# A change to a kernel

A Trainium2 kernel in Tile for eight cores. Each change is traced through the code before it is run; then its result is given, and at the end why.

## The inputs

From the reference program:

~~~python
kernel_name = 'mk_flamingo_gated_d1_seqx_r4_3bbf6c'
~~~

The reference program's inputs, by name, type and shape, before any split over the cores:

~~~text
x: bfloat16 [16, 256, 256]
ctx_1024: bfloat16 [16, 256, 256]
g_xattn: bfloat16 [1]
g_ffn: bfloat16 [1]
L0_xattn_Wq: bfloat16 [256, 256]
L0_xattn_bq: bfloat16 [256]
L0_xattn_Wk: bfloat16 [256, 256]
L0_xattn_bk: bfloat16 [256]
L0_xattn_Wv: bfloat16 [256, 256]
L0_xattn_bv: bfloat16 [256]
L0_xattn_Wo: bfloat16 [256, 256]
L0_xattn_bo: bfloat16 [256]
L0_ffn_w_router: bfloat16 [256, 8]
L0_ffn_w1: bfloat16 [8, 256, 512]
L0_ffn_w3: bfloat16 [8, 256, 512]
L0_ffn_w2: bfloat16 [8, 512, 256]
L0_ffn_ws1: bfloat16 [256, 512]
L0_ffn_ws3: bfloat16 [256, 512]
L0_ffn_ws2: bfloat16 [512, 256]
~~~

## The kernel

This version passes the check below.

~~~python
from concourse import mybir
import concourse.bass as bass
dt = mybir.dt
AF = mybir.ActivationFunctionType
ALU = mybir.AluOpType
AX = mybir.AxisListType
BF, F32 = dt.bfloat16, dt.float32
CAP = 96.0
UNSAFE_SQ = (4.0 * 60.0) ** 2
def input_shard_spec():
    ax = ("core_a", "core_b", "hbm")
    return {"x": (ax, None, None), "ctx_1024": (ax, None, None)}
def kernel(tc, ins, outs):
    nc = tc.nc
    x, ctx, out = ins["x"], ins["ctx_1024"], outs[0]
    w = {k[3:]: v for k, v in ins.items() if k.startswith("L0_")}
    with (
        tc.sbuf_pool(name="cst", bufs=1) as C,
        tc.sbuf_pool(name="wk", bufs=3) as W,
        tc.psum_pool(name="ps2", bufs=2) as P2,
        tc.psum_pool(name="ps3", bufs=3) as P3,
        tc.psum_pool(name="ps1", bufs=1) as P1,
    ):
        ones = C.tile([128, 128], BF, name="ones")
        nc.vector.memset(ones[:], 1.0)
        zrow = C.tile([128, 512], BF, name="zrow")
        nc.vector.memset(zrow[:], 0.0)
        ident = C.tile([128, 128], BF, name="ident")
        nc.gpsimd.affine_select(out=ident[:], in_=ones[:], compare_op=ALU.is_equal, fill=0.0, base=0,
                                pattern=[[-1, 128]], channel_multiplier=1)
        mhalf = C.tile([128, 2], F32, name="mhalf")
        nc.vector.memset(mhalf[:], -0.5)
        wn = {nm: C.tile([128, 2, 256], BF, name=nm + "_n") for nm in ("Wk", "Wq", "Wv", "Wo")}
        x_sb = C.tile([128, 2, 2, 256], BF, name="x_sb")
        c_sb = C.tile([128, 2, 2, 256], BF, name="c_sb")
        def ldw(eng, nm):
            eng.dma_start(out=wn[nm][:], in_=w["xattn_" + nm][:, :].rearrange("(t p) d -> p t d", p=128))
        def ldc(eng, b):
            eng.dma_start(out=c_sb[:, b], in_=ctx[b].rearrange("(t p) d -> p t d", p=128))
        def ldx(eng, g):
            eng.dma_start(out=x_sb[:, g], in_=x[:, g * 128:(g + 1) * 128, :].rearrange("b p d -> p b d"))
        bqr = C.tile([1, 256], BF, name="bqr")
        bvb = C.tile([128, 256], BF, name="bvb")
        bob = C.tile([128, 256], BF, name="bob")
        gx = C.tile([128, 2], BF, name="gx")
        wr = C.tile([128, 2, 8], BF, name="wr")
        ldx(nc.sync, 0)
        ldc(nc.scalar, 0)
        ldw(nc.sync, "Wk")
        ldw(nc.scalar, "Wq")
        warm = C.tile([128, 2], F32, name="warm")
        nc.scalar.activation(warm[:], mhalf[:], AF.Exp)
        nc.sync.dma_start(out=bqr[:], in_=w["xattn_bq"][None, :])
        ldw(nc.sync, "Wv")
        nc.sync.dma_start(out=bvb[:], in_=w["xattn_bv"][None, :].to_broadcast([128, 256]))
        ldc(nc.sync, 1)
        ldx(nc.sync, 1)
        nc.sync.dma_start(out=gx[:, 0:1], in_=ins["g_xattn"][None, :].to_broadcast([128, 1]))
        nc.sync.dma_start(out=gx[:, 1:2], in_=ins["g_ffn"][None, :].to_broadcast([128, 1]))
        ldw(nc.sync, "Wo")
        nc.sync.dma_start(out=bob[:], in_=w["xattn_bo"][None, :].to_broadcast([128, 256]))
        nc.sync.dma_start(out=wr[:], in_=w["ffn_w_router"][:, :].rearrange("(k p) e -> p k e", p=128))
        ws1 = C.tile([128, 2, 512], BF, name="ws1")
        ws3 = C.tile([128, 2, 512], BF, name="ws3")
        ws2 = C.tile([128, 4, 256], BF, name="ws2")
        nc.sync.dma_start(out=ws1[:], in_=w["ffn_ws1"][:, :].rearrange("(k p) h -> p k h", p=128))
        nc.sync.dma_start(out=ws3[:], in_=w["ffn_ws3"][:, :].rearrange("(k p) h -> p k h", p=128))
        nc.sync.dma_start(out=ws2[:], in_=w["ffn_ws2"][:, :].rearrange("(k p) d -> p k d", p=128))
        w1 = C.tile([128, 8, 2, 512], BF, name="w1")
        w3 = C.tile([128, 8, 2, 512], BF, name="w3")
        w2 = C.tile([128, 8, 4, 256], BF, name="w2")
        for e in range(8):
            nc.sync.dma_start(out=w1[:, e], in_=w["ffn_w1"][e].rearrange("(k p) h -> p k h", p=128))
            nc.sync.dma_start(out=w3[:, e], in_=w["ffn_w3"][e].rearrange("(k p) h -> p k h", p=128))
            nc.sync.dma_start(out=w2[:, e], in_=w["ffn_w2"][e].rearrange("(k p) d -> p k d", p=128))
        pm = P1.tile([128, 512], F32, name="pm", tag="o")
        def warm_pe(n, cols=512):
            for _ in range(n):
                nc.tensor.matmul(pm[:, 0:cols], ones[:], zrow[:, 0:cols], start=True, stop=True)
        warm_pe(6)
        V = C.tile([128, 2, 2, 16, 17], BF, name="V")
        nc.gpsimd.memset(V[:, :, :, :, 16:17], 1.0)
        hb = C.tile([128, 8], BF, name="hb")
        with nc.allow_low_precision("sums of zeros and a single one"):
            nc.vector.tensor_reduce(hb[:], ident[:].rearrange("p (j d) -> p j d", d=16), axis=AX.X, op=ALU.add)
        mcol = C.tile([128, 2], F32, name="mcol")
        nc.vector.tensor_reduce(mcol[:], hb[:].rearrange("p (i r) -> p r i", r=2), axis=AX.X, op=ALU.add)
        ltri = C.tile([128, 128], BF, name="ltri")
        nc.gpsimd.affine_select(out=ltri[:], in_=ones[:], compare_op=ALU.is_gt, fill=0.0, base=0,
                                pattern=[[1, 128]], channel_multiplier=-1)
        iota1 = C.tile([128, 128], BF, name="iota1")
        nc.gpsimd.iota(iota1[:], pattern=[[1, 128]], base=1, channel_multiplier=0, allow_small_or_imprecise_dtypes=True)
        bcol = C.tile([128, 2], F32, name="bcol")
        tg = C.tile([128, 2], F32, name="tg")
        def tr(dst, src):
            nc.tensor.transpose(dst, src, ident[:])
        def copy(eng, dst, src):
            if eng == "a":
                nc.scalar.copy(dst, src)
            else:
                nc.vector.tensor_copy(dst, src)
        def wT(nm, eng, scale=None, P=P3, tag="m"):
            t = C.tile([128, 2, 256], BF, name=nm + "_T")
            pt = P.tile([128, 2, 2, 128], BF, name="pt", tag=tag)
            for k in range(2):
                for r in range(2):
                    tr(pt[:, k, r, :], wn[nm][:, r, k * 128:(k + 1) * 128])
            if scale is not None:
                nc.vector.tensor_scalar(t[:], pt[:].rearrange("p k r f -> p k (r f)"), scale, None, ALU.mult)
            else:
                copy(eng, t[:], pt[:].rearrange("p k r f -> p k (r f)"))
            return t
        def transT(srcs, dst, eng):
            pt = P3.tile([128, 2, 2, 128], BF, name="pt", tag="m")
            for i, s in enumerate(srcs):
                for k in range(2):
                    tr(pt[:, k, i, :], s[:, k * 128:(k + 1) * 128])
            copy(eng, dst, pt[:].rearrange("p k r f -> p k (r f)"))
        def layernorm(src, dst, eng=None):
            n = src.shape[1]
            st = W.tile([128, n, 6], F32, name="st", tag="st")
            mv = W.tile([128, n, 2], F32, name="mv", tag="mv")
            for i in range(n):
                nc.vector.bn_stats(st[:, i, :], src[:, i, :])
                nc.vector.bn_aggr(mv[:, i, :], st[:, i, :])
            ve = W.tile([128, n], F32, name="ve", tag="ve")
            nc.vector.tensor_scalar(ve[:], mv[:, :, 1], 1e-5, None, ALU.add)
            rs = W.tile([128, n], F32, name="rs", tag="rs")
            nc.gpsimd.tensor_tensor(rs[:], ve[:], mhalf[:, 0:n], ALU.pow)
            for i in range(n):
                (eng or nc.vector).tensor_scalar(dst[:, i, :], src[:, i, :], mv[:, i, 0:1], rs[:, i:i + 1], ALU.subtract, ALU.mult)
        kT = C.tile([128, 2, 2, 256], BF, name="kT")
        qr = C.tile([128, 2, 2, 256], BF, name="qr")
        qT = C.tile([128, 2, 2, 2, 2, 128], BF, name="qT")
        xn = C.tile([128, 2, 2, 256], BF, name="xn")
        cT = C.tile([128, 2, 2, 256], BF, name="cT")
        xnT = C.tile([128, 2, 2, 256], BF, name="xnT")
        def kproj(b, h, eng):
            pp = P3.tile([128, 256], F32, name="pp", tag="m")
            for k in range(2):
                nc.tensor.matmul(pp[:], wkT[:, k, h * 128:(h + 1) * 128], cT[:, b, k, :], start=k == 0, stop=k == 1)
            copy(eng, kT[:, b, h], pp[:])
        def vproj(b):
            pp = P3.tile([128, 2, 256], F32, name="pp", tag="m")
            for t in range(2):
                for k in range(2):
                    nc.tensor.matmul(pp[:, t, :], cT[:, b, k, t * 128:(t + 1) * 128], wvT[:, k, :], start=k == 0, stop=k == 1)
            for t in range(2):
                nc.vector.tensor_tensor(V[:, b, t, :, 0:16], pp[:, t].rearrange("p (h d) -> p h d", d=16),
                                        bvb[:].rearrange("p (h d) -> p h d", d=16), ALU.add)
        def xtrans(g, bs, eng):
            n = len(bs)
            pt = P3.tile([128, 2, n * 128], BF, name="pt", tag="m")
            for i, b in enumerate(bs):
                for k in range(2):
                    tr(pt[:, k, i * 128:(i + 1) * 128], xn[:, g, b, k * 128:(k + 1) * 128])
            copy(eng, xnT[:, g, :, bs[0] * 128:(bs[0] + n) * 128], pt[:])
        def qproj(g, bs, h, eng):
            n = len(bs) * 128
            cols = slice(bs[0] * 128, bs[0] * 128 + n)
            pp = P3.tile([128, n], F32, name="pp", tag="m")
            for k in range(2):
                nc.tensor.matmul(pp[:], wqT[:, k, h * 128:(h + 1) * 128], xnT[:, g, k, cols], start=k == 0, stop=k == 1)
            if eng == "a":
                nc.scalar.activation(qr[:, g, h, cols], pp[:], AF.Identity, bias=bcol[:, h:h + 1])
            else:
                nc.vector.tensor_scalar(qr[:, g, h, cols], pp[:], bcol[:, h:h + 1], None, ALU.add)
            for par in range(2):
                nc.vector.tensor_scalar(qT[:, g, par, h].rearrange("p b t -> p (b t)")[:, cols], qr[:, g, h, cols],
                                        mcol[:, par:par + 1], None, ALU.mult)
        x2 = C.tile([128, 2, 2, 256], F32, name="x2")
        xb = C.tile([128, 2, 2, 256], F32, name="xb")
        xn2 = C.tile([128, 2, 2, 256], BF, name="xn2")
        xn2T = C.tile([128, 2, 2, 256], BF, name="xn2T")
        pos, pTs = {}, {}
        def S(j):
            g, b, h, ip = j // 8, (j // 4) % 2, (j // 2) % 2, 2 * (j % 2)
            ps = P2.tile([128, 2, 2, 2, 128], F32, name="ps", tag="s")
            for kc in range(2):
                for i in range(2):
                    r = 32 * (ip + i)
                    nc.tensor.matmul(ps[:, i, kc], kT[r:r + 32, b, h, kc * 128:(kc + 1) * 128],
                                     qT[r:r + 32, g, :, h, b, :], start=True, stop=True)
            pT = W.tile([128, 2, 2, 2, 128], BF, name="pT", tag="pT", bufs=4)
            nc.scalar.activation(pT[:], ps[:], AF.Exp, scale=0.25)
            pTs[j] = pT
        def PV(j):
            b, h, ip = (j // 4) % 2, (j // 2) % 2, 2 * (j % 2)
            if j % 4 == 0:
                pos[j // 4] = P1.tile([128, 16, 17], F32, name="po", tag="o")
            po, pT = pos[j // 4], pTs[j]
            for i in range(2):
                for par in range(2):
                    hd = h * 8 + 2 * (ip + i) + par
                    for kc in range(2):
                        nc.tensor.matmul(po[:, hd, :], pT[:, i, kc, par, :], V[:, b, kc, hd, :], start=kc == 0, stop=kc == 1)
        ons, oTs = {}, {}
        def norm(u):
            po = pos[u]
            rec = W.tile([128, 16], F32, name="rec", tag="rec")
            nc.vector.reciprocal(rec[:], po[:, :, 16])
            on = W.tile([128, 256], BF, name="on", tag="on")
            nc.vector.tensor_tensor(on[:].rearrange("p (h d) -> p h d", d=16), po[:, :, 0:16],
                                    rec[:].unsqueeze(2).to_broadcast([128, 16, 16]), ALU.mult)
            ons[u] = on
        def post1a(u):
            g, b = u // 2, u % 2
            on = ons[u]
            pt = P3.tile([128, 256], BF, name="pt", tag="m")
            for k in range(2):
                tr(pt[:, k * 128:(k + 1) * 128], on[:, k * 128:(k + 1) * 128])
            oT = W.tile([128, 256], BF, name="oT", tag="oT")
            nc.vector.tensor_copy(oT[:], pt[:])
            oTs[u] = oT
        def post1b(u):
            g, b = u // 2, u % 2
            oT = oTs[u]
            pw = P3.tile([128, 256], F32, name="pw", tag="m")
            for k in range(2):
                nc.tensor.matmul(pw[:], oT[:, k * 128:(k + 1) * 128], woT[:, k, :], start=k == 0, stop=k == 1)
            nc.vector.tensor_tensor(x2[:, g, b, :], pw[:], xb[:, g, b, :], ALU.add)
            layernorm(x2[:, g, b:b + 1, :], xn2[:, g, b:b + 1, :])
        lgs = [C.tile([128, 2, 8], F32, name=f"lg{g}") for g in range(2)]
        def post2(u):
            g, b = u // 2, u % 2
            pt2 = P3.tile([128, 2, 128], BF, name="pt2", tag="m")
            for k in range(2):
                tr(pt2[:, k, :], xn2[:, g, b, k * 128:(k + 1) * 128])
            nc.vector.tensor_copy(xn2T[:, g, :, b * 128:(b + 1) * 128], pt2[:])
            pl = P3.tile([128, 8], F32, name="pl", tag="m")
            for k in range(2):
                nc.tensor.matmul(pl[:], xn2T[:, g, k, b * 128:(b + 1) * 128], wr[:, k, :], start=k == 0, stop=k == 1)
            nc.vector.tensor_copy(lgs[g][:, b, :], pl[:])
        M = C.tile([128, 2, 2, 8], BF, name="M")
        cwb = C.tile([128, 2, 2, 8], BF, name="cwb")
        rks = [C.tile([128, 2, 8], F32, name=f"rk{g}") for g in range(2)]
        cw2 = C.tile([128, 2, 2, 8], F32, name="cw2")
        csort = C.tile([128, 2, 8], F32, name="csort")
        ctop = C.tile([128, 2, 8], F32, name="ctop")
        code = C.tile([1, 2], dt.int32, name="code")
        codes = [None, None]
        frac8 = C.tile([128, 8], F32, name="frac8")
        nc.gpsimd.iota(frac8[:], pattern=[[1, 8]], base=0, channel_multiplier=0, allow_small_or_imprecise_dtypes=True)
        unsafe = C.tile([1, 1], F32, name="unsafe")
        def bounds():
            sqk = C.tile([128, 2, 2, 256], BF, name="sqk")
            sqq = C.tile([128, 2, 2, 256], BF, name="sqq")
            for b in range(2):
                nc.gpsimd.tensor_tensor(sqk[:, b], kT[:, b], kT[:, b], ALU.mult)
            for g in range(2):
                nc.gpsimd.tensor_tensor(sqq[:, g], qr[:, g], qr[:, g], ALU.mult)
            pb = P3.tile([128, 2, 8, 8], F32, name="pb", tag="m")
            for i, sq in enumerate((sqk, sqq)):
                for j in range(8):
                    nc.tensor.matmul(pb[:, i, j, :], sq[:, j // 4, (j // 2) % 2, (j % 2) * 128:(j % 2 + 1) * 128], hb[:], start=True, stop=True)
            mk = W.tile([128, 2], BF, name="mk", tag="mk")
            nc.vector.tensor_reduce(mk[:], pb[:].rearrange("p i j h -> p i (j h)"), axis=AX.X, op=ALU.max)
            pk = P3.tile([1, 2, 128], F32, name="pk", tag="m")
            for i in range(2):
                nc.tensor.matmul(pk[:, i, :], mk[:, i:i + 1], ident[:], start=True, stop=True)
            kk = W.tile([1, 2], F32, name="kk", tag="kk")
            nc.vector.tensor_reduce(kk[:], pk[:], axis=AX.X, op=ALU.max)
            nc.vector.tensor_scalar(unsafe[:], kk[:, 0:1], kk[:, 1:2], UNSAFE_SQ, ALU.mult, ALU.is_gt)
            nc.vector.tensor_scalar(unsafe[:], unsafe[:], 4.0, None, ALU.mult)
        def flags(g):
            pn = P3.tile([128, 8], F32, name="pn", tag="m")
            for b in range(2):
                nc.tensor.matmul(pn[:], ones[:], M[:, g, b, :], start=b == 0, stop=b == 1)
            nc.vector.scalar_tensor_tensor(csort[:, g], frac8[:], 1.0 / 16.0, pn[:], ALU.mult, ALU.add)
            cf = W.tile([1, 9], F32, name="cf", tag="cf")
            nc.vector.tensor_scalar(cf[:, 0:8], csort[0:1, g], CAP + 0.75, None, ALU.is_gt)
            nc.vector.tensor_copy(cf[:, 8:9], unsafe[:])
            cs = W.tile([1, 1], F32, name="cs", tag="cs")
            nc.vector.tensor_reduce(cs[:], cf[:], axis=AX.X, op=ALU.add)
            nc.vector.tensor_copy(code[:, g:g + 1], cs[:])
            codes[g] = nc.values_load(code[0:1, g:g + 1], min_val=0, max_val=12)
        def overflow(g, i):
            nc.vector.max(ctop[:, g], csort[:, g])
            sel = W.tile([128, 8], F32, name="sel", tag="sel")
            nc.vector.tensor_scalar(sel[:], csort[:, g], ctop[:, g, i:i + 1], None, ALU.is_equal)
            tmp = W.tile([128, 2, 8], F32, name="tmp", tag="tmp")
            ei = W.tile([128, 1], F32, name="ei", tag="ei")
            nc.vector.tensor_tensor(tmp[:, 0], sel[:], frac8[:], ALU.mult)
            nc.vector.tensor_reduce(ei[:], tmp[:, 0], axis=AX.X, op=ALU.add)
            eint = W.tile([1, 1], dt.int32, name="eint", tag="eint")
            nc.vector.tensor_copy(eint[:], ei[0:1, :])
            e = nc.tensor.value_load(eint[0:1, 0:1], min_val=0, max_val=7)
            rki = W.tile([128, 2], F32, name="rki", tag="rki")
            cwi = W.tile([128, 2], BF, name="cwi", tag="cwi")
            for src, dst in ((rks[g][:], rki), (cwb[:, g], cwi)):
                nc.vector.tensor_tensor(tmp[:], src, sel[:].unsqueeze(1).to_broadcast([128, 2, 8]), ALU.mult)
                with nc.allow_low_precision("one nonzero term"):
                    nc.vector.tensor_reduce(dst[:], tmp[:], axis=AX.X, op=ALU.add)
            G = W.tile([128, 2, 128], BF, name="Go", tag="Go", bufs=1)
            for t in range(2):
                nc.vector.tensor_scalar(G[:, t], iota1[:], CAP, rki[:, t:t + 1], ALU.add, ALU.is_equal)
            px = P3.tile([128, 2, 128], F32, name="pxo", tag="m")
            for k in range(2):
                for t in range(2):
                    nc.tensor.matmul(px[:, k], xn2[:, g, t, k * 128:(k + 1) * 128], G[:, t], start=t == 0, stop=t == 1)
            xo = W.tile([128, 2, 128], BF, name="xo", tag="xo", bufs=1)
            nc.vector.tensor_copy(xo[:], px[:])
            pc = P3.tile([128, 1], F32, name="pco", tag="m")
            for t in range(2):
                nc.tensor.matmul(pc[:], G[:, t], cwi[:, t:t + 1], start=t == 0, stop=t == 1)
            cs = W.tile([128, 1], F32, name="cso", tag="cso")
            nc.vector.tensor_scalar(cs[:], pc[:], tg3[:, 2:3], None, ALU.mult)
            pg = P3.tile([128, 2, 128], BF, name="pgo", tag="m")
            for t in range(2):
                tr(pg[:, t], G[:, t])
            gt = W.tile([128, 2, 128], BF, name="gto", tag="gto", bufs=1)
            nc.vector.tensor_copy(gt[:], pg[:])
            p = P2.tile([128, 2, 4, 128], F32, name="p", tag="s")
            for wi, wt in enumerate((w1, w3)):
                wf = wt[:].rearrange("p e k h -> p (e k h)")
                for c in range(4):
                    for k in range(2):
                        nc.tensor.matmul(p[:, wi, c], wf[:, bass.ds(e * 1024 + (k * 512 + c * 128), 128)], xo[:, k],
                                         start=k == 0, stop=k == 1)
            h = W.tile([128, 4, 128], BF, name="h", tag="h")
            act_mul(h[:], p[:, 0], p[:, 1], [128, 4, 128], False, None)
            py = P3.tile([128, 256], F32, name="py", tag="m")
            wf = w2[:].rearrange("p e c d -> p (e c d)")
            for c in range(4):
                nc.tensor.matmul(py[:], h[:, c], wf[:, bass.ds(e * 1024 + c * 256, 256)], start=c == 0, stop=c == 3)
            ys = W.tile([128, 256], BF, name="ys", tag="ys")
            nc.vector.tensor_scalar(ys[:], py[:], cs[:], None, ALU.mult)
            for t in range(2):
                nc.tensor.matmul(accs[g][:, t, :], gt[:, t], ys[:], start=False, stop=True, skip_group_check=True)
        def redo(g):
            for b in range(2):
                po = P3.tile([128, 16, 17], F32, name="po", tag="m")
                for hd in range(16):
                    h, i, par = hd // 8, (hd % 8) // 2, hd % 2
                    ps = P2.tile([128, 256], F32, name="psq", tag="s")
                    nc.tensor.matmul(ps[:], qT[32 * i:32 * i + 32, g, par, h, b, :], kT[32 * i:32 * i + 32, b, h, :], start=True, stop=True)
                    mx = W.tile([128, 1], F32, name="mx", tag="mx")
                    nc.vector.tensor_reduce(mx[:], ps[:], axis=AX.X, op=ALU.max)
                    nc.vector.tensor_scalar(mx[:], mx[:], -0.25, None, ALU.mult)
                    pe = W.tile([128, 256], BF, name="pe", tag="on")
                    nc.scalar.activation(pe[:], ps[:], AF.Exp, bias=mx[:], scale=0.25)
                    pt = P3.tile([128, 2, 128], BF, name="pt", tag="m")
                    for k in range(2):
                        tr(pt[:, k], pe[:, k * 128:(k + 1) * 128])
                    pT = W.tile([128, 2, 128], BF, name="pTr", tag="oT")
                    nc.vector.tensor_copy(pT[:], pt[:])
                    for k in range(2):
                        nc.tensor.matmul(po[:, hd, :], pT[:, k], V[:, b, k, hd, :], start=k == 0, stop=k == 1)
                u = 2 * g + b
                pos[u] = po
                norm(u)
                post1a(u)
                post1b(u)
                post2(u)
            route(g)
            nc.vector.tensor_scalar(cw2[:, g], cwb[:, g], tg3[:, 2:3], None, ALU.mult)
            for cp in range(2):
                SG1(g, cp, False)
            SG2(g, accs[g])
            for e in range(8):
                hs = W.tile([128, 4, 256], BF, name="hs", tag="hs")
                for cp in range(2):
                    p = P2.tile([128, 2, 2, 256], F32, name="p", tag="s")
                    for wi, wt in enumerate((w1, w3)):
                        for ci in range(2):
                            c = cp * 2 + ci
                            for k in range(2):
                                nc.tensor.matmul(p[:, wi, ci, :], wt[:, e, k, c * 128:(c + 1) * 128], xn2T[:, g, k, :],
                                                 start=k == 0, stop=k == 1)
                    act_mul(hs[:, cp * 2:cp * 2 + 2, :], p[:, 0], p[:, 1], [128, 2, 256], False, None)
                for t in range(2):
                    py = P3.tile([128, 256], F32, name="py", tag="m")
                    for c in range(4):
                        nc.tensor.matmul(py[:], hs[:, c, t * 128:(t + 1) * 128], w2[:, e, c, :], start=c == 0, stop=c == 3)
                    nc.vector.scalar_tensor_tensor(x2[:, g, t, :], py[:], cw2[:, g, t, e:e + 1], x2[:, g, t, :], ALU.mult, ALU.add)
        def route(g):
            lg = lgs[g]
            m8 = W.tile([128, 2, 8], F32, name="m8", tag="m8")
            for b in range(2):
                nc.vector.max(m8[:, b, :], lg[:, b, :])
            nc.vector.tensor_tensor(M[:, g], lg[:], m8[:, :, 1:2].to_broadcast([128, 2, 8]), ALU.is_ge)
            pr = P3.tile([128, 2, 8], F32, name="pr", tag="m")
            nc.tensor.matmul(pr[:, 0, :], ltri[:], M[:, g, 0, :], start=True, stop=True)
            nc.tensor.matmul(pr[:, 1, :], ltri[:], M[:, g, 1, :], start=True, stop=False)
            nc.tensor.matmul(pr[:, 1, :], ones[:], M[:, g, 0, :], start=False, stop=True)
            df = W.tile([128, 2, 8], F32, name="df", tag="df")
            nc.vector.tensor_tensor(df[:], lg[:], m8[:, :, 0:1].to_broadcast([128, 2, 8]), ALU.subtract)
            ex = W.tile([128, 2, 8], F32, name="ex", tag="ex")
            nc.scalar.activation(ex[:], df[:], AF.Exp)
            rk = rks[g]
            nc.vector.scalar_tensor_tensor(rk[:], pr[:], 1.0, M[:, g], ALU.add, ALU.mult)
            sm = W.tile([128, 2], F32, name="sm", tag="sm")
            nc.vector.tensor_reduce(sm[:], ex[:], axis=AX.X, op=ALU.add)
            rc = W.tile([128, 2], F32, name="rc", tag="rc")
            nc.vector.reciprocal(rc[:], sm[:])
            nc.vector.tensor_tensor(ex[:], ex[:], M[:, g], ALU.mult)
            nc.vector.tensor_tensor(cwb[:, g], ex[:], rc[:].unsqueeze(2).to_broadcast([128, 2, 8]), ALU.mult)
        def act_mul(h_out, p1, p3, shape, tanh_form, scal):
            sl = W.tile(shape, BF, name="sl", tag="sl")
            if tanh_form:
                nc.scalar.activation(sl[:], p1, AF.Tanh, scale=0.5)
                u = W.tile(shape, BF, name="u", tag="u")
                nc.vector.scalar_tensor_tensor(u[:], sl[:], 1.0, p1, ALU.add, ALU.mult)
                sl = u
            else:
                nc.scalar.activation(sl[:], p1, AF.Silu)
            if scal is None:
                nc.vector.tensor_tensor(h_out, p3, sl[:], ALU.mult)
            else:
                nc.vector.scalar_tensor_tensor(h_out, p3, scal, sl[:], ALU.mult, ALU.mult)
        accs, hss = {}, {}
        def SG1(g, cp, tanh_form):
            if cp == 0:
                hss[g] = W.tile([128, 4, 256], BF, name="hs", tag="hs")
            hs = hss[g]
            p = P2.tile([128, 2, 2, 256], F32, name="p", tag="s")
            for wi, wt in enumerate((ws1, ws3)):
                for ci in range(2):
                    c = cp * 2 + ci
                    for k in range(2):
                        nc.tensor.matmul(p[:, wi, ci, :], wt[:, k, c * 128:(c + 1) * 128], xn2T[:, g, k, :],
                                         start=k == 0, stop=k == 1)
            act_mul(hs[:, cp * 2:cp * 2 + 2, :], p[:, 0], p[:, 1], [128, 2, 256], tanh_form, tg3[:, 1:2] if tanh_form else tg3[:, 0:1])
        def SG2(g, acc=None):
            if acc is None:
                acc = (P1 if g else P3).tile([128, 2, 256], F32, name="acc", tag="mo"[g])
                accs[g] = acc
            nc.tensor.matmul(acc[:].rearrange("p a b -> p (a b)"), zrow[0:1, 0:128], zrow[0:1, :], start=True, stop=False, skip_group_check=True)
            hs = hss[g]
            for t in range(2):
                for c in range(4):
                    nc.tensor.matmul(acc[:, t, :], hs[:, c, t * 128:(t + 1) * 128], ws2[:, c, :], start=False, stop=False,
                                     skip_group_check=True)
        Gs = [C.tile([128, 2, 8, 128], BF, name=f"G{g}") for g in range(2)]
        GTs = [C.tile([128, 8, 2, 128], BF, name=f"GT{g}") for g in range(2)]
        xgs = [C.tile([128, 2, 2, 512], BF, name=f"xg{g}") for g in range(2)]
        csls = [C.tile([128, 8], F32, name=f"csl{g}") for g in range(2)]
        def Gbuild(g, hf):
            for e in range(4 * hf, 4 * hf + 4):
                for t in range(2):
                    nc.vector.tensor_scalar(Gs[g][:, t, e, :], iotc[:], rks[g][:, t, e:e + 1], None, ALU.is_equal)
        def gather(g, hf):
            px = P2.tile([128, 2, 512], F32, name="px", tag="s")
            for k in range(2):
                for t in range(2):
                    nc.tensor.matmul(px[:, k, :], xn2[:, g, t, k * 128:(k + 1) * 128],
                                     Gs[g][:, t, 4 * hf:4 * hf + 4, :].rearrange("p e r -> p (e r)"), start=t == 0, stop=t == 1)
                copy("av"[k], xgs[g][:, hf, k], px[:, k])
        def gslot(g, ntanh):
            pc = P3.tile([128, 8], F32, name="pc", tag="m")
            for e in range(8):
                for t in range(2):
                    nc.tensor.matmul(pc[:, e:e + 1], Gs[g][:, t, e, :], cwb[:, g, t, e:e + 1], start=t == 0, stop=t == 1)
            if ntanh:
                nc.vector.tensor_scalar(csls[g][:, 0:ntanh], pc[:, 0:ntanh], tg3[:, 0:1], None, ALU.mult)
            nc.vector.tensor_scalar(csls[g][:, ntanh:8], pc[:, ntanh:8], tg3[:, 2:3], None, ALU.mult)
        def gtrans(g, hf, eng):
            pg = P3.tile([128, 4, 2, 128], BF, name="pg", tag="m")
            for e in range(4):
                for t in range(2):
                    tr(pg[:, e, t, :], Gs[g][:, t, 4 * hf + e, :])
            copy(eng, GTs[g][:, 4 * hf:4 * hf + 4], pg[:])
        hts, yss = {}, {}
        def G1(g, e, tanh_form):
            p = P2.tile([128, 2, 4, 128], F32, name="p", tag="s")
            for wi, wt in enumerate((w1[:, e], w3[:, e])):
                for c in range(4):
                    for k in range(2):
                        nc.tensor.matmul(p[:, wi, c, :], wt[:, k, c * 128:(c + 1) * 128],
                                         xgs[g][:, e // 4, k, (e % 4) * 128:(e % 4 + 1) * 128], start=k == 0, stop=k == 1)
            h = W.tile([128, 4, 128], BF, name="h", tag="h")
            act_mul(h[:], p[:, 0], p[:, 1], [128, 4, 128], tanh_form, None)
            hts[g, e] = h
        def G2(g, e):
            h = hts[g, e]
            py = P3.tile([128, 256], F32, name="py", tag="m")
            for c in range(4):
                nc.tensor.matmul(py[:], h[:, c, :], w2[:, e, c, :], start=c == 0, stop=c == 3)
            ys = W.tile([128, 256], BF, name="ys", tag="ys")
            nc.scalar.mul(ys[:], py[:], csls[g][:, e:e + 1])
            yss[g, e] = ys
        def SC(g, e):
            for t in range(2):
                nc.tensor.matmul(accs[g][:, t, :], GTs[g][:, e, t, :], yss[g, e][:], start=False, stop=e == 7 and t == 1, skip_group_check=True)
        mine = C.tile([128, 2, 2, 256], BF, name="mine")
        every = [C.tile([128, 8, 512], BF, name=f"every{g}") for g in range(2)]
        def finish(g):
            def total():
                nc.vector.tensor_tensor(mine[:, g], accs[g][:], x2[:, g], ALU.add)
            total()
            with tc.If(codes[g] > 0):
                with tc.If(codes[g] > 3) as c:
                    redo(g)
                with c.Else():
                    overflow(g, 0)
                    with tc.If(codes[g] > 1):
                        overflow(g, 1)
                        with tc.If(codes[g] > 2):
                            overflow(g, 2)
                total()
            with tc.collective(replica_groups=[list(range(8))], shared_outs=[every[g][:]], sems=1) as cc:
                (recv,) = cc.sems
                cc.remote_dma_broadcast_einops(every[g][:], mine[:, g].rearrange("p t d -> p (t d)"),
                                               remote_sem=recv, repeat="R p f -> S p R f")
                cc.wait_inc(recv, 16, acquire=[every[g][:]])
            for b in range(2):
                nc.sync.dma_start(out=out[:, g * 128:(g + 1) * 128, :].rearrange("(r b) p d -> b p r d", b=2)[b],
                                  in_=every[g][:].rearrange("p r (b d) -> b p r d", b=2)[b])
        iotc = C.tile([128, 128], BF, name="iotc")
        nc.vector.tensor_scalar(iotc[:], iota1[:], 96.5, None, ALU.is_lt)
        nc.vector.tensor_tensor(iotc[:], iotc[:], iota1[:], ALU.mult)
        nc.vector.tensor_scalar(iotc[:], iotc[:], 0.25, None, ALU.max)
        transT([c_sb[:, 0, t, :] for t in range(2)], cT[:, 0], "a")
        layernorm(x_sb[:, 0, 0:1], xn[:, 0, 0:1])
        wkT = wT("Wk", "v")
        wqT = wT("Wq", "a", P=P2, tag="s")
        xtrans(0, (0,), "v")
        warm_pe(1, 128)
        for h in range(2):
            nc.tensor.matmul(pm[:, h:h + 1], bqr[:, h * 128:(h + 1) * 128], ones[0:1, 0:1], start=True, stop=True)
        nc.vector.tensor_copy(bcol[:], pm[:, 0:2])
        kproj(0, 0, "a")
        wvT = wT("Wv", "v", P=P2, tag="s")
        qproj(0, (0,), 0, "v")
        S(0)
        kproj(0, 1, "a")
        qproj(0, (0,), 1, "v")
        S(1)
        transT([c_sb[:, 1, t, :] for t in range(2)], cT[:, 1], "v")
        layernorm(x_sb[:, 0, 1:2], xn[:, 0, 1:2])
        vproj(0)
        S(2)
        xtrans(0, (1,), "v")
        PV(0)
        kproj(1, 0, "v")
        S(3)
        qproj(0, (1,), 0, "v")
        PV(1)
        kproj(1, 1, "v")
        qproj(0, (1,), 1, "v")
        S(4)
        PV(2)
        vproj(1)
        S(5)
        PV(3)
        norm(0)
        nc.scalar.activation(tg[:], gx[:], AF.Tanh)
        tg3 = C.tile([128, 3], F32, name="tg3")
        for i, s in enumerate((1.0 / 3.0, 1.0 / 6.0, 2.0 / 3.0)):
            nc.gpsimd.tensor_scalar(tg3[:, i:i + 1], tg[:, 1:2], s, None, ALU.mult)
        tbo = C.tile([128, 256], F32, name="tbo")
        nc.gpsimd.tensor_scalar(tbo[:], bob[:], tg[:, 0:1], None, ALU.mult)
        nc.gpsimd.tensor_tensor(xb[:, 0, 0, :], tbo[:], x_sb[:, 0, 0, :], ALU.add)
        woT = wT("Wo", "v", scale=tg[:, 0:1])
        S(6)
        PV(4)
        post1a(0)
        layernorm(x_sb[:, 1], xn[:, 1], nc.gpsimd)
        S(7)
        PV(5)
        post1b(0)
        for g, b in ((0, 1), (1, 0), (1, 1)):
            nc.gpsimd.tensor_tensor(xb[:, g, b, :], tbo[:], x_sb[:, g, b, :], ALU.add)
        xtrans(1, (0, 1), "v")
        PV(6)
        qproj(1, (0, 1), 0, "v")
        qproj(1, (0, 1), 1, "v")
        bounds()
        S(8)
        PV(7)
        norm(1)
        post2(0)
        S(9)
        PV(8)
        post1a(1)
        S(10)
        PV(9)
        post1b(1)
        S(11)
        PV(10)
        post2(1)
        S(12)
        PV(11)
        norm(2)
        route(0)
        SG1(0, 0, True)
        S(13)
        PV(12)
        post1a(2)
        Gbuild(0, 0)
        S(14)
        PV(13)
        post1b(2)
        SG1(0, 1, True)
        Gbuild(0, 1)
        flags(0)
        S(15)
        PV(14)
        post2(2)
        gather(0, 0)
        PV(15)
        norm(3)
        gather(0, 1)
        SG2(0)
        post1a(3)
        NT = 2
        G1(0, 0, True)
        post1b(3)
        gslot(0, NT)
        gtrans(0, 0, "a")
        G1(0, 1, True)
        G2(0, 0)
        post2(3)
        route(1)
        gtrans(0, 1, "a")
        G1(0, 2, NT > 2)
        G2(0, 1)
        SC(0, 0)
        Gbuild(1, 0)
        flags(1)
        for e in range(2, 8):
            if e < 7:
                G1(0, e + 1, False)
            else:
                SG1(1, 0, False)
            if e == 3:
                Gbuild(1, 1)
            G2(0, e)
            SC(0, e - 1)
            if e == 4:
                gather(1, 0)
            if e == 5:
                gather(1, 1)
            if e == 6:
                gslot(1, 0)
        SG1(1, 1, False)
        SC(0, 7)
        finish(0)
        gtrans(1, 0, "v")
        SG2(1)
        gtrans(1, 1, "v")
        G1(1, 0, False)
        for e in range(8):
            if e < 7:
                G1(1, e + 1, False)
            G2(1, e)
            if e > 0:
                SC(1, e - 1)
        SC(1, 7)
        finish(1)
~~~

## The check

Each version is built for the chip and then run in the instruction-level simulator with its race detector on. The run must end, and the outputs must be finite and agree with the reference within bounds. A version can fail by a data race, a semaphore race, a deadlock, NaN or inf, wrong values, a read of memory that it has not written, or a refusal by the build. The simulator fills memory that was never written with NaN and refuses most reads of bytes that still belong to an earlier tile. Tile gives a tile its slot at its first write; tiles of one tag take their slots in the order in which the code first writes them, while other ready work may be reordered; a deadlock over slots is found when the kernel is built.

## Change 1, to the kernel above

~~~diff
--- before.py
+++ after.py
@@ -60,15 +60,13 @@
         ldw(nc.sync, "Wo")
         nc.sync.dma_start(out=bob[:], in_=w["xattn_bo"][None, :].to_broadcast([128, 256]))
         nc.sync.dma_start(out=wr[:], in_=w["ffn_w_router"][:, :].rearrange("(k p) e -> p k e", p=128))
-        ws1 = C.tile([128, 2, 512], BF, name="ws1")
-        ws3 = C.tile([128, 2, 512], BF, name="ws3")
-        ws2 = C.tile([128, 4, 256], BF, name="ws2")
-        nc.sync.dma_start(out=ws1[:], in_=w["ffn_ws1"][:, :].rearrange("(k p) h -> p k h", p=128))
-        nc.sync.dma_start(out=ws3[:], in_=w["ffn_ws3"][:, :].rearrange("(k p) h -> p k h", p=128))
-        nc.sync.dma_start(out=ws2[:], in_=w["ffn_ws2"][:, :].rearrange("(k p) d -> p k d", p=128))
-        w1 = C.tile([128, 8, 2, 512], BF, name="w1")
-        w3 = C.tile([128, 8, 2, 512], BF, name="w3")
-        w2 = C.tile([128, 8, 4, 256], BF, name="w2")
+        w1 = C.tile([128, 9, 2, 512], BF, name="w1")
+        w3 = C.tile([128, 9, 2, 512], BF, name="w3")
+        w2 = C.tile([128, 9, 4, 256], BF, name="w2")
+        ws1, ws3, ws2 = w1[:, 8], w3[:, 8], w2[:, 8]
+        nc.sync.dma_start(out=ws1, in_=w["ffn_ws1"][:, :].rearrange("(k p) h -> p k h", p=128))
+        nc.sync.dma_start(out=ws3, in_=w["ffn_ws3"][:, :].rearrange("(k p) h -> p k h", p=128))
+        nc.sync.dma_start(out=ws2, in_=w["ffn_ws2"][:, :].rearrange("(k p) d -> p k d", p=128))
         for e in range(8):
             nc.sync.dma_start(out=w1[:, e], in_=w["ffn_w1"][e].rearrange("(k p) h -> p k h", p=128))
             nc.sync.dma_start(out=w3[:, e], in_=w["ffn_w3"][e].rearrange("(k p) h -> p k h", p=128))
@@ -234,9 +232,10 @@
         M = C.tile([128, 2, 2, 8], BF, name="M")
         cwb = C.tile([128, 2, 2, 8], BF, name="cwb")
         rks = [C.tile([128, 2, 8], F32, name=f"rk{g}") for g in range(2)]
-        cw2 = C.tile([128, 2, 2, 8], F32, name="cw2")
+        cw2 = C.tile([128, 2, 9], F32, name="cw2")
+        onr = C.tile([128, 2, 256], BF, name="onr")
         csort = C.tile([128, 2, 8], F32, name="csort")
-        ctop = C.tile([128, 2, 8], F32, name="ctop")
+        ctop = C.tile([128, 2, 16], F32, name="ctop")
         code = C.tile([1, 2], dt.int32, name="code")
         codes = [None, None]
         frac8 = C.tile([128, 8], F32, name="frac8")
@@ -275,9 +274,8 @@
             nc.vector.tensor_copy(code[:, g:g + 1], cs[:])
             codes[g] = nc.values_load(code[0:1, g:g + 1], min_val=0, max_val=12)
         def overflow(g, i):
-            nc.vector.max(ctop[:, g], csort[:, g])
             sel = W.tile([128, 8], F32, name="sel", tag="sel")
-            nc.vector.tensor_scalar(sel[:], csort[:, g], ctop[:, g, i:i + 1], None, ALU.is_equal)
+            nc.vector.tensor_scalar(sel[:], csort[:, g], ctop[:, g, bass.ds(i, 1)], None, ALU.is_equal)
             tmp = W.tile([128, 2, 8], F32, name="tmp", tag="tmp")
             ei = W.tile([128, 1], F32, name="ei", tag="ei")
             nc.vector.tensor_tensor(tmp[:, 0], sel[:], frac8[:], ALU.mult)
@@ -328,51 +326,67 @@
             for t in range(2):
                 nc.tensor.matmul(accs[g][:, t, :], gt[:, t], ys[:], start=False, stop=True, skip_group_check=True)
         def redo(g):
+            kf, qf = kT[:].rearrange("p b h t -> p (b h t)"), qT[:, g].rearrange("p r h b t -> p (r h b t)")
+            vf, of = V[:].rearrange("p b k h d -> p (b k h d)"), onr[:].rearrange("p b d -> p (b d)")
             for b in range(2):
-                po = P3.tile([128, 16, 17], F32, name="po", tag="m")
-                for hd in range(16):
-                    h, i, par = hd // 8, (hd % 8) // 2, hd % 2
-                    ps = P2.tile([128, 256], F32, name="psq", tag="s")
-                    nc.tensor.matmul(ps[:], qT[32 * i:32 * i + 32, g, par, h, b, :], kT[32 * i:32 * i + 32, b, h, :], start=True, stop=True)
-                    mx = W.tile([128, 1], F32, name="mx", tag="mx")
-                    nc.vector.tensor_reduce(mx[:], ps[:], axis=AX.X, op=ALU.max)
-                    nc.vector.tensor_scalar(mx[:], mx[:], -0.25, None, ALU.mult)
-                    pe = W.tile([128, 256], BF, name="pe", tag="on")
-                    nc.scalar.activation(pe[:], ps[:], AF.Exp, bias=mx[:], scale=0.25)
-                    pt = P3.tile([128, 2, 128], BF, name="pt", tag="m")
+                with tc.For_i(0, 2) as h:
+                    po = P2.tile([128, 8, 17], F32, name="pr", tag="s")
+                    kh = W.tile([128, 256], BF, name="kh", tag="kh", bufs=1)
+                    qh = W.tile([128, 2, 128], BF, name="qh", tag="qh", bufs=1)
+                    vh = W.tile([128, 2, 8, 17], BF, name="vh", tag="vh", bufs=1)
+                    nc.vector.tensor_copy(kh[:], kf[:, bass.ds(h * 256 + b * 512, 256)])
+                    for par in range(2):
+                        nc.vector.tensor_copy(qh[:, par], qf[:, bass.ds(h * 256 + (par * 512 + b * 128), 128)])
                     for k in range(2):
-                        tr(pt[:, k], pe[:, k * 128:(k + 1) * 128])
-                    pT = W.tile([128, 2, 128], BF, name="pTr", tag="oT")
-                    nc.vector.tensor_copy(pT[:], pt[:])
-                    for k in range(2):
-                        nc.tensor.matmul(po[:, hd, :], pT[:, k], V[:, b, k, hd, :], start=k == 0, stop=k == 1)
+                        nc.vector.tensor_copy(vh[:, k].rearrange("p j d -> p (j d)"), vf[:, bass.ds(h * 136 + (b * 2 + k) * 272, 136)])
+                    for j in range(8):
+                        r, par = 32 * (j // 2), j % 2
+                        ps = P3.tile([128, 256], F32, name="psq", tag="m")
+                        nc.tensor.matmul(ps[:], qh[r:r + 32, par], kh[r:r + 32], start=True, stop=True)
+                        mx = W.tile([128, 1], F32, name="mx", tag="mx")
+                        nc.vector.tensor_reduce(mx[:], ps[:], axis=AX.X, op=ALU.max)
+                        nc.vector.tensor_scalar(mx[:], mx[:], -0.25, None, ALU.mult)
+                        pe = W.tile([128, 256], BF, name="pe", tag="on")
+                        nc.scalar.activation(pe[:], ps[:], AF.Exp, bias=mx[:], scale=0.25)
+                        pt = P3.tile([128, 2, 128], BF, name="pt", tag="m")
+                        for k in range(2):
+                            tr(pt[:, k], pe[:, k * 128:(k + 1) * 128])
+                        pT = W.tile([128, 2, 128], BF, name="pTr", tag="oT")
+                        nc.vector.tensor_copy(pT[:], pt[:])
+                        for k in range(2):
+                            nc.tensor.matmul(po[:, j, :], pT[:, k], vh[:, k, j], start=k == 0, stop=k == 1)
+                    rec = W.tile([128, 8], F32, name="rec", tag="rec")
+                    nc.vector.reciprocal(rec[:], po[:, :, 16])
+                    nc.vector.tensor_tensor(of[:, bass.ds(h * 128 + b * 256, 128)].rearrange("p (h d) -> p h d", d=16), po[:, :, 0:16],
+                                            rec[:].unsqueeze(2).to_broadcast([128, 8, 16]), ALU.mult)
+            for b in range(2):
                 u = 2 * g + b
-                pos[u] = po
-                norm(u)
+                ons[u] = onr[:, b]
                 post1a(u)
                 post1b(u)
                 post2(u)
             route(g)
-            nc.vector.tensor_scalar(cw2[:, g], cwb[:, g], tg3[:, 2:3], None, ALU.mult)
-            for cp in range(2):
-                SG1(g, cp, False)
-            SG2(g, accs[g])
-            for e in range(8):
+            nc.vector.tensor_scalar(cw2[:, :, 0:8], cwb[:, g], tg3[:, 2:3], None, ALU.mult)
+            nc.vector.tensor_copy(cw2[:, :, 8:9], tg3[:, 0:1].unsqueeze(1).to_broadcast([128, 2, 1]))
+            w1f, w3f = (wt[:].rearrange("p e k h -> p (e k h)") for wt in (w1, w3))
+            w2f, cwf = w2[:].rearrange("p e c d -> p (e c d)"), cw2[:].rearrange("p t e -> p (t e)")
+            with tc.For_i(0, 9) as e:
                 hs = W.tile([128, 4, 256], BF, name="hs", tag="hs")
                 for cp in range(2):
                     p = P2.tile([128, 2, 2, 256], F32, name="p", tag="s")
-                    for wi, wt in enumerate((w1, w3)):
+                    for wi, wf in enumerate((w1f, w3f)):
                         for ci in range(2):
                             c = cp * 2 + ci
                             for k in range(2):
-                                nc.tensor.matmul(p[:, wi, ci, :], wt[:, e, k, c * 128:(c + 1) * 128], xn2T[:, g, k, :],
+                                nc.tensor.matmul(p[:, wi, ci, :], wf[:, bass.ds(e * 1024 + (k * 512 + c * 128), 128)], xn2T[:, g, k, :],
                                                  start=k == 0, stop=k == 1)
                     act_mul(hs[:, cp * 2:cp * 2 + 2, :], p[:, 0], p[:, 1], [128, 2, 256], False, None)
                 for t in range(2):
                     py = P3.tile([128, 256], F32, name="py", tag="m")
                     for c in range(4):
-                        nc.tensor.matmul(py[:], hs[:, c, t * 128:(t + 1) * 128], w2[:, e, c, :], start=c == 0, stop=c == 3)
-                    nc.vector.scalar_tensor_tensor(x2[:, g, t, :], py[:], cw2[:, g, t, e:e + 1], x2[:, g, t, :], ALU.mult, ALU.add)
+                        nc.tensor.matmul(py[:], hs[:, c, t * 128:(t + 1) * 128], w2f[:, bass.ds(e * 1024 + c * 256, 256)], start=c == 0, stop=c == 3)
+                    nc.vector.scalar_tensor_tensor(x2[:, g, t, :], py[:], cwf[:, bass.ds(e + t * 9, 1)], x2[:, g, t, :], ALU.mult, ALU.add)
+            nc.vector.tensor_copy(mine[:, g], x2[:, g])
         def route(g):
             lg = lgs[g]
             m8 = W.tile([128, 2, 8], F32, name="m8", tag="m8")
@@ -492,12 +506,10 @@
                 with tc.If(codes[g] > 3) as c:
                     redo(g)
                 with c.Else():
-                    overflow(g, 0)
-                    with tc.If(codes[g] > 1):
-                        overflow(g, 1)
-                        with tc.If(codes[g] > 2):
-                            overflow(g, 2)
-                total()
+                    nc.vector.max(ctop[:, g, 0:8], csort[:, g])
+                    with tc.For_i(0, codes[g]) as i:
+                        overflow(g, i)
+                    total()
             with tc.collective(replica_groups=[list(range(8))], shared_outs=[every[g][:]], sems=1) as cc:
                 (recv,) = cc.sems
                 cc.remote_dma_broadcast_einops(every[g][:], mine[:, g].rearrange("p t d -> p (t d)"),
~~~

### Trace

1. Hunks in order.
 - Weights: `ws1, ws3, ws2` become views of `w1[:, 8], w3[:, 8], w2[:, 8]`, tiles grown from 8 to 9 experts.
 - Small tiles: `cw2` becomes [128, 2, 9] without a `g` axis, `onr` is new, `ctop` goes to 16 columns per `g`.
 - `overflow`: the `max` moves out, and the pointer scalar is now at `bass.ds(i, 1)`.
 - `redo`: attention runs in `tc.For_i(0, 2)`, with `po` on tag "s", `psq` on tag "m", and new `kh`, `qh`, `vh` at bufs=1. Experts run in `tc.For_i(0, 9)`, with the shared one as e = 8. `mine` is written at the end.
 - - `finish`: `max` once, then `tc.For_i(0, codes[g])`, and the second `total()` only in the Else branch.

2. Weight tiles. `w1` per partition is 9·2·512·2 = 18432 bytes, against 16384 + 2048 before, and `w2` is 9·4·256·2 = 18432 likewise. `ws1` is [128, 2, 512] after the index, so `wt[:, k, c * 128:(c + 1) * 128]` in `SG1` still has the right rank, and `ws2[:, c, :]` is [128, 256]. Index 8 is filled by `dma_start(out=ws1, ...)`, and indices 0 to 7 by the loop below. The flat views in `overflow` keep the stride of 1024 with e at most 7. New SBUF is about 1024 + 512 + 512 + 544 + 64 bytes, small.

3. Attention offsets. `kT` is (b, h, t) with strides 512, 256, 1, matching `h * 256 + b * 512`. `qT[:, g]` is (par, h, b, t) with strides 512, 256, 128, 1, matching `h * 256 + (par * 512 + b * 128)`. `V` is (b, k, hd, d) with k stride 272; eight heads take 136, matching `h * 136 + (b * 2 + k) * 272`. The last trip, h = 1, b = 1, k = 1, covers 136 + 816 = 952 to 1088, exactly 2·2·272. The `q` maximum is 256 + 512 + 128 = 896, plus 128 gives 1024, the row length. Dynamic steps stay along the free dimension, so no partition is reached through a later dim.

4. Heads. Old `i = (hd % 8) // 2` and `par = hd % 2` become `r = 32 * (j // 2)` and `par = j % 2`. For j = 0 this is rows 0..31, for j = 3 rows 32..63 with par 1, for j = 7 rows 96..127. `qh[r:r + 32, par]` is [32, 128] and `kh[r:r + 32]` is [32, 256], giving `ps` [128, 256]. Both operands start in the same row strip. `vh[:, k, j]` is [128, 17].

5. Can the swapped PSUM tags starve? Banks: "s" is 2 slots of 2 banks, "m" 3 of 1, "o" 1, total 8. For g = 0, `accs[0]` sits in one "m" slot until `total()` in the Else, which comes later in the text. Two "m" slots remain. At j = 0, `ps` takes one and `pt` the other. At j = 1 the new `ps` needs the slot of the old `ps`, whose last reader is the `Exp`, which waits on nothing later. `pt` of j = 1 follows the copy into `pT`. `po` keeps one "s" slot for the trip, and nothing else in the body uses "s". In the expert loop `p` has "s" with `po` released, and `py` has "m". No cycle arises.

6. PSUM accumulation in `po`: 8·17·4 = 544 bytes, one bank. Each j does `start=k == 0`, `stop=k == 1`, with the pair adjacent for one j. As the Trainium skill's PSUM page states, first_mm clears bits and not data, so completed heads keep their sums. The vector reads after all eight heads are dependencies on the same tile. The division reads `po` as its only PSUM tensor, so the one-PSUM-input limit for VectorE holds.

7. Who writes `onr` before `post1a`? For each b, trips h = 0 and 1 write columns `h * 128 + b * 256` to +128, so 512 columns are covered by four trips. Head 8h + j lands at (8h + j)·16, the old layout. `ons[u] = onr[:, b]` is [128, 256], and `tr` slices it by 128. `norm` is no longer called in `redo`, so stale `pos` is not read.

8. Expert loop. `cw2[:, :, 0:8]` gets cwb·(2/3)tanh. Column 8 gets `tg3[:, 0:1]` broadcast to [128, 2, 1], which is tanh/3. The old shared path put that same factor into `act_mul` with `tanh_form=False`, so applying it after the linear down projection is equal up to rounding. `cwf` offset `e + t * 9` at e = 8, t = 1 is 17, inside 18. `w1f` at e = 8 reaches 8192 + 896 + 128 = 9216, the whole row. Middle trip e = 4: columns 4096 on, expert 4. `hs` has three slots; for g = 0 `hss[1]` holds one, leaving two.

9. Is the accumulator double counted or lost? `post1b` resets x2 to attention plus residual, the loop adds nine terms, and `mine` is copied from x2. The accumulator no longer takes part, and the `total()` that added it is now under Else. So the redo result is complete.

10. Overflow loop. In the Else, codes is 1..3 at run time. Trips i = 0..2 pick `ctop[:, g, i]`, the same experts as before. The bound from `max_val=12` lets i be 11, and 16 columns contain that. Columns 8..15 are never written, but i above 2 cannot occur since the branch needs codes at most 3. `csort` does not change between trips, so one `max` suffices. `overflow` adds into `accs[g]` with `start=False`, and `total()` follows the loop.

11. Loop-carried hazards: bufs=1 tiles `kh`, `qh`, `vh`, `Go`, `xo`, and x2, are reused over trips. The default `For_i` back edge drains and barriers all engines, which orders trip n before trip n + 1. `codes[g]` comes from `nc.values_load`, used already as a condition; as a loop bound it is a register value. Whether remote ready signals could meet a loop's semaphore reset is not visible in the printed lines.

12. Weighing. Offsets, shapes, slots and scales agree everywhere. The riskiest new access is the dynamic pointer scalar `ctop[:, g, bass.ds(i, 1)]` under a runtime trip count, closed by the 16-column `ctop` and by the Else under `codes[g] > 3`. What remains is how the builder takes loops nested in conditionals. The forecast is a pass.

Verdict before the run: it passes the check (chance of passing: 82 in 100).

### Result

The version deadlocked.

~~~text
concourse.bass_interp.DeadlockException: Deadlock detected!
Tile psq_1328 (needed by I-1307, BassTileLoopBlock from kernel.py::332) is waiting for a slot of tag 'm' of pool 'ps3' (bufs=3); only 1 of that tag's slots is held (by acc_869), but this control-flow block can't start until as many are free as its body uses.
If the tiles on a line above must be live at the same time, raise bufs= for their tag or give some of them another tag.
Core 0 deadlocked waiting for tile slot psq_1328 (space=PSUM, bytes=262144, tag=Some("m_ps3_104")) in instruction I-1307
Core 0, ins I-1443, BassTileLoopBlock from kernel.py::332 deadlocked waiting for instruction I-1432, InstActivation from kernel.py::350 to start in instruction I-1443
Core 0, ins I-1443, BassTileLoopBlock from kernel.py::332 deadlocked waiting for instruction I-1429, InstTensorReduce from kernel.py::347 to start in instruction I-1443
Core 0, ins I-1443, BassTileLoopBlock from kernel.py::332 deadlocked waiting for instruction I-1311, BassTileBranchHintPlaceholder from kernel.py::332 to start in instruction I-1443
Core 0, ins I-1443, BassTileLoopBlock from kernel.py::332 deadlocked waiting for instruction I-1308, BassTileBranchHintPlaceholder from kernel.py::332 to start in instruction I-1443
Core 0, ins I-1443, BassTileLoopBlock from kernel.py::332 deadlocked waiting for instruction I-1437, InstTensorCopy from kernel.py::355 to start in instruction I-1443
Core 0, ins I-1443, BassTileLoopBlock from kernel.py::332 deadlocked waiting for instruction I-1434, InstMatmult from kernel.py::94 to start in instruction I-1443
Core 0, ins I-1443, BassTileLoopBlock from kernel.py::332 deadlocked waiting for instruction I-1324, InstTensorCopy from kernel.py::339 to start in instruction I-1443
Core 0, ins I-1443, BassTileLoopBlock from kernel.py::332 deadlocked waiting for instruction I-1340, InstMatmult from concourse/kerne
~~~

## Trying a fix

The message's first line names `psq_1328`, tag 'm' of `ps3` with bufs=3, and one slot held by `acc_869`; its last line is cut. As the message puts it, this loop block can't start until as many of that tag's slots are free as its body uses. The new `tc.For_i(0, 2)` writes eight `psq` and eight `pt` on "m", which fill all three slots. `SG2(0)` put `accs[0]` there too, and `total()` under Else, later in the text, still reads it: 3 needed, 2 free. Step 5 let the tiles rotate over the two left. The overflow loop likely fails the same way: `pxo`, `pco`, `pgo` and `py` are four "m" tiles. One repair is to leave "m" whole for both loops. Tag "o" does it: `norm(3)` last reads `po` before `SG2(0)`, and `SG2(1)` follows `finish(0)`. That cures both without changing either body.

~~~diff
--- before.py
+++ after.py
@@ -438,5 +438,5 @@
         def SG2(g, acc=None):
             if acc is None:
-                acc = (P1 if g else P3).tile([128, 2, 256], F32, name="acc", tag="mo"[g])
+                acc = P1.tile([128, 2, 256], F32, name="acc", tag="o")
                 accs[g] = acc
             nc.tensor.matmul(acc[:].rearrange("p a b -> p (a b)"), zrow[0:1, 0:128], zrow[0:1, :], start=True, stop=False, skip_group_check=True)
~~~

With `acc` on "o", no tile holds "m" across a loop in either `finish`. The two accumulators take the one "o" slot in turn, the second after the last `total()` of group 0, so no cycle arises; banks stay 4 + 3 + 1 = 8. The expert loop needs one "hs" slot beside `hss[1]`. What the deadlock may have hidden is the runtime-bounded loop with its dynamic pointer scalar and `value_load`. A pass is likelier than not. Chance of passing: 77 in 100.

The patched version passed the check.

The run confirms that freeing "m" of `acc` cures the fault for the check; the patched version was not run on a chip. "The message's first line" is in fact its second. "The `overflow` loop likely fails the same way" was a guess, and so was "cures both": the message names only the attention loop, and the patch frees "m" for the `overflow` loop too. Given up is freedom of order: `SG2(0)` waits for `norm(3)`, `SG2(1)` for group 0's last `acc` read.

## Why change 1 failed

The rule that decides the case comes from the message alone: a loop block cannot start "until as many are free as its body uses". Reuse inside the body does not count towards that.

The slot of `accs[0]` could not be released first, because its remaining uses, in `overflow` and `total()`, are in the Else, after the loop. Group 1 was never exposed, since `tag="mo"[g]` put its accumulator on "o".

Before the change the heads were a Python `range` loop with `psq` on "s", so no loop block claimed "m" there.

The `overflow` loop differs in that its body uses `accs[g]` itself. The run before the patch names only the attention loop. The expert loop has just two tiles on "m", both named `py`, so by the count two free slots are enough for it.

On a chip. The build stops while the instructions are being ordered, so no program exists and nothing reaches a chip.

The trace in hindsight. Step 5 went wrong. It held the right numbers, `accs[0]` in one "m" slot until the Else and two slots left, then argued "At j = 1 the new `ps` needs the slot of the old `ps`" and ended with "No cycle arises". That assumes the body takes slots tile by tile as earlier ones are freed, as straight-line code does. It never asked what a `For_i` block must have free before it starts.

Step 5 also did not count the `overflow` loop, whose body creates four tiles on "m". Step 12 repeated the error in "Offsets, shapes, slots and scales agree everywhere", which is false for the slots. It left loops nested in conditionals open, but did not connect that to slots. The patched version leaves the loop bodies as they were and moves the tile that outlives them.

To carry over. When a Python loop becomes a `For_i` whose body creates tiles, count the slots of each tag that the body uses against those left free by tiles living past the loop. Reuse between tiles inside the body does not show that the block can start.
